# A change to a kernel

A Trainium2 kernel in raw Bass. Each change is traced through the code before it is run; then its result is given, and at the end why.

## The inputs

From the reference program:

~~~python
kernel_name = 'mk_macaron_d1_jaxref_r4_02c34a'
~~~

The reference program's inputs, by name, type and shape:

~~~text
L0_attn_x: float32 [8, 512, 256]
L0_attn_Wq: float32 [256, 256]
L0_attn_Wk: float32 [256, 256]
L0_attn_Wv: float32 [256, 256]
L0_attn_Wb: float32 [256, 4]
L0_attn_qc_w: float32 [256, 4]
L0_attn_kc_w: float32 [256, 4]
L0_attn_vc_w: float32 [256, 4]
L0_attn_fir_s: float32 [4, 64, 3]
L0_attn_fir_l: float32 [4, 64, 31]
L0_attn_gW1: float32 [1280, 128]
L0_attn_gb1: float32 [128]
L0_attn_gW2: float32 [128, 4]
L0_attn_gb2: float32 [4]
L0_attn_temp: float32 [4]
L0_attn_eps_floor: float32 [4, 4]
L0_attn_onorm_w: float32 [64]
L0_attn_Wo: float32 [256, 256]
L0_ffn_w1: float32 [256, 1024]
L0_ffn_b1: float32 [1024]
L0_ffn_w2: float32 [1024, 256]
L0_ffn_b2: float32 [256]
~~~

## The kernel

This version passes the check below. Parts that the changes do not touch are left out, as marked.

~~~python
from contextlib import ExitStack
import concourse.bass as bass
from concourse import mybir
F32 = mybir.dt.float32
F32R = mybir.dt.float32r
ALU = mybir.AluOpType
ACT = mybir.ActivationFunctionType
AX = mybir.AxisListType
SEQS, T, C = 8, 512, 256
P = 128
TILES = T // P
HALVES = C // P
HEADS, D = 4, 64
HID = 1024
KT = HID // P
CHUNK = 32
CPT = P // CHUNK
UNITS = TILES * HEADS
BR = 4
CONV = 4
# ... lines 21 to 26 left out
def macaron_kernel(nc, x, Wq, Wk, Wv, Wb, qc_w, kc_w, vc_w, fir_s, fir_l, gW1, gb1, gW2, gb2,
                   temp, eps_floor, onorm_w, Wo, w1, b1, w2, b2, out):
    ctx = ExitStack()
    with ctx:
        def sb(name, shape, dt=F32):
            return ctx.enter_context(nc.sbuf_tensor(name, shape, dt))
        def sem(name):
            return ctx.enter_context(nc.semaphore(name))
# ... lines 35 to 38 left out
        ident = sb("ident", [P, P])
# ... lines 40 to 44 left out
        wqkv_hi, wqkv_lo = sb("wqkv_hi", [P, 3, HALVES, C], F32R), sb("wqkv_lo", [P, 3, HALVES, C], F32R)
        wo_hi, wo_lo = sb("wo_hi", [P, HALVES, C], F32R), sb("wo_lo", [P, HALVES, C], F32R)
        wh_hi, wh_lo = sb("wh_hi", [P, HALVES, P], F32R), sb("wh_lo", [P, HALVES, P], F32R)
# ... lines 48 to 58 stand in the diff
        floor_b = sb("floor_b", [P, HEADS, BR])
        onorm_col = sb("onorm_col", [P, 1])
        arena = sb("arena", [P, 8, TILES * C])
# ... lines 62 to 73 left out
        sq = arena[:, 5, :].rearrange("p (n t) -> p n t", n=2)
        sq_u = arena[:, 5, :].rearrange("p (u d) -> p u d", u=UNITS)
# ... lines 76 to 81 left out
        xt_hi, xt_lo = sb("xt_hi", [P, HALVES, T], F32R), sb("xt_lo", [P, HALVES, T], F32R)
# ... lines 83 to 89 left out
        qk_fm = sb("qk_fm", [P, HALVES, 2, T])
        v_fm = sb("v_fm", [P, HALVES, T])[:, :, :]
# ... lines 92 to 95 left out
        y_half = v_shift[0:D, 2:4, 32:WIDE]
        l_pair = v_shift[:, 4, 32:WIDE].rearrange("p (u j) -> p u j", j=CHUNK)
# ... lines 98 to 104 stand in the diff
        l_tok = sb("l_tok", [P, UNITS, CHUNK])
        at_tok = sb("at_tok", [P, UNITS, P])
# ... lines 107 to 111 left out
        ms_tok, mx_tok = sb("ms_tok", [P, UNITS + HEADS, BR]), sb("mx_tok", [P, UNITS + HEADS, BR])
        stat_fm = sb("stat_fm", [P, T])
# ... lines 114 to 124 left out
        def stat_row(n):
            return stat_rows[n // 8][:, n % 8, :]
# ... lines 127 to 136 stand in the diff
        emptied = [sem(f"emptied{n}") for n in range(8)]
        STATE = 7
        MERGE = [("y1", (5, 6)), ("x12", (0, 1)), ("t21", (7,)), ("y2", (5, 6)), ("xab", (0, 1))]
        RECUR = [("rec", (5, 6)), ("o", (0, 1) * TILES), ("state", (STATE,))]
        FFN_A = [("upa", (2, 3) + (2,) * (KT - 2)), ("outa", (3, 4))]
        STATS = [("dv_t", (3, 4, 0, 1)), ("gate", (7, 2, 5, 6))]
# ... lines 143 to 156 stand in the diff
        back = [MERGE, RECUR, STATS, STAT, LOGIT, MIX, FFN_C]
        both = [MERGE, RECUR, FFN_A, STATS, LN2, V, STAT, K, LOGIT, FIR, Q, MIX, V_T, FFN_C, L_OFF]
        ORDER = {"head": sum(front + [NEXT], first), "body": sum(both + [NEXT], []),
# ... lines 160 to 165 stand in the diff
                self.mode = mode
                self.i = None if mode == "head" else i
                self.j = 0 if mode == "head" else None if mode == "tail" else i + 1
# ... lines 169 to 187 left out
        def claim(pe, at, what, k=0):
            b, uses, _ = content(at, what, k)
            pe.wait_ge(emptied[b], uses)
            return BANKS[b], filled[b]
        def where(at, what, k=0):
            b, _, _ = content(at, what, k)
            return BANKS[b], filled[b]
        def arrive(eng, at, what, k=0):
            b, _, fills = content(at, what, k)
            eng.wait_ge(filled[b], fills)
            return BANKS[b], emptied[b]
        def copied(eng, at, what, k=0):
            b, uses, _ = content(at, what, k)
            eng.wait_ge(emptied[b], uses + 1)
# ... lines 202 to 223 left out
        silu_made = sem("silu_made")
        v_stored = sem("v_stored")
        v_shifted = sem("v_shifted")
        kq_squared = sem("kq_squared")
# ... lines 228 to 245 left out
        dl_made = sem("dl_made")
        stat_squared = sem("stat_squared")
        stat_used = sem("stat_used")
        max_made = sem("max_made")
        stat_made = sem("stat_made")
        pre_made = sem("pre_made")
        hm_made = sem("hm_made")
        lshift_made = sem("lshift_made")
        exp_made = sem("exp_made")
        mix_made = sem("mix_made")
# ... lines 256 to 258 left out
        norm_made = sem("norm_made")
        passed = sem("passed")
# ... lines 261 to 275 stand in the diff
        block = ctx.enter_context(nc.Block())
        @block.sync
        def _(sp):
            sp.sem_inc(y_stored, 1)
            loads = 0
            def load(dst, src, **kw):
                nonlocal loads
                loads += 1
                sp.dma_start(dst, src, **kw).then_inc(c_loaded, 16)
            def load_x(n):
                src = x_v[n:n + 1] if isinstance(n, int) else x_v[bass.ds(n, 1)]
                sp.dma_start(x_in[:, :, :], src.rearrange("a p t c -> (a p) t c")).then_inc(x_loaded, 16)
# ... lines 288 to 294 left out
            sp.dma_start(wh_st, gW1[0:C, :].rearrange("(k p) n -> p k n", p=P)).then_inc(w_loaded, 16)
# ... lines 296 to 300 left out
            for s in range(CONV):
                rows = slice(32 * s, 32 * s + 32)
                load(taps_l[rows, :, 1:LONG + 1], fir_l.rearrange("h d j -> (h d) j").rearrange("(g c) j -> c g j", c=32))
                load(taps_s[rows, :, 1:SHORT + 1], fir_s.rearrange("h d j -> (h d) j").rearrange("(g c) j -> c g j", c=32))
            rows = gW1[C:C + 3 * BR * D, :].rearrange("(s d) n -> d s n", d=D)
# ... lines 306 to 328 left out
            sp.wait_ge(const_made, CONST_MADE)
            def one_pass(at):
                if at.front:
# ... lines 332 to 335 left out
                    sp.wait_ge(silu_made, 6 * j + 2)
                    sp.dma_start(v_dram.rearrange("h p t -> p h t"), v_fm).then_inc(v_stored, 16)
                    sp.wait_ge(v_stored, 16 * j + 16)
                    for s in range(CONV):
                        sp.dma_start(v_shift[32 * s:32 * s + 32, :, PAD + s:PAD + T],
                                     v_dram.rearrange("h (g c) t -> c (h g) t", c=32)[:, :, 0:T - s]).then_inc(v_shifted, 16)
# ... lines 342 to 366 left out
            sp.wait_ge(y_stored, SEQS * 16 + 1)
        @block.gpsimd
        def _(pool):
            made = 0
            def make(ins):
                nonlocal made
                made += 1
                ins.then_inc(const_made, 1)
                pool.wait_ge(const_made, made)
# ... lines 376 to 379 left out
            make(pool.memset(ident[:, :], 0.0))
            make(pool.affine_select(out=ident[:, :], in_=ident[:, :], compare_op=ALU.not_equal, fill=1.0, base=0,
                                    pattern=[[-1, P]], channel_multiplier=1))
# ... lines 383 to 389 stand in the diff
                make(pool.affine_select(out=low_strict[rows, :], in_=low_strict[rows, :], compare_op=ALU.is_gt, fill=0.0,
                                        base=0, pattern=[[-1, CHUNK]], channel_multiplier=1))
                make(pool.affine_select(out=eye32[rows, :], in_=eye32[rows, :], compare_op=ALU.not_equal, fill=1.0,
                                        base=0, pattern=[[-1, CHUNK]], channel_multiplier=1))
            make(pool.affine_select(out=up_incl[:, :], in_=up_incl[:, :], compare_op=ALU.is_ge, fill=0.0,
                                    base=0, pattern=[[1, P]], channel_multiplier=-1))
# ... lines 396 to 409 stand in the diff
            assert made == CONST_MADE, ("CONST_MADE", made)
            pool.wait_ge(setup_dve, SETUP_FFN)
            def one_pass(at):
                if at.back:
                    pool.wait_ge(y_stored, 16 * at.i + 1)
                    pool.wait_ge(x1_made, 2 * at.i + 2)
                    pool.sem_inc(passed, 1)
                    pool.tensor_copy(x2_tok[:, :, :], x1_tok[:, :, :]).then_inc(x2_begun, 1)
                    pool.wait_ge(x2_begun, at.i + 1)
                if at.front:
# ... lines 420 to 428 left out
                    for k in range(1, CHUNK - 1):
# ... lines 430 to 432 left out
                        pool.tensor_tensor(prod, l_inv[:, k + 1:, k:k + 1].broadcast_to(shape),
                                           l_inv[:, k:k + 1, 0:k].broadcast_to(shape), ALU.mult).then_inc(inverted, 1)
                        n += 1
                        pool.wait_ge(inverted, INV_STEPS * j + n)
                        pool.tensor_tensor(l_inv[:, k + 1:, 0:k], l_inv[:, k + 1:, 0:k], prod, ALU.add).then_inc(inverted, 1)
# ... lines 438 to 440 left out
                    pool.sem_inc(passed, 1)
# ... lines 442 to 444 left out
                    pool.sem_inc(passed, 1)
# ... lines 446 to 449 left out
                    pool.sem_inc(passed, 1)
# ... lines 451 to 459 left out
        def _(act):
            act.wait_ge(ffn_loaded, 4 * 16)
            def root(n, seq):
                act.wait_ge(var_made[n], seq + 1)
                act.activation(std[n], std[n], ACT.Sqrt).then_inc(std_made[n], 1)
            def high(at, n, seq, what):
                for h in range(HALVES):
                    bank, _ = arrive(act, at, what, h)
                    act.activation(xt_hi[:, h, :], bank, ACT.Copy).then_inc(xhi_made[n], 1)
# ... lines 469 to 473 left out
            def out_of(at, what, k, dst, func=ACT.Copy, src=None, **kw):
                bank, read = arrive(act, at, what, k)
                act.activation(dst, bank if src is None else src(bank), func, **kw).then_inc(read, 1)
            def stat_square(at, n):
# ... lines 478 to 482 left out
                src = (dv_tok if n % 2 else f_tok)[:, us, :, :].rearrange("p u s d -> p (u s d)")
                act.activation(sq[:, n % 2, :], src, ACT.Square).then_inc(stat_squared, 1)
            def one_pass(at):
                i, j = at.i, at.j
                def tap(m):
# ... lines 488 to 490 left out
                    act.activation(conv_acc[:, m % 2, :], bank, ACT.Identity,
                                   scale=conv_col[:, KQV[m // 2], m % 2, CONV - 1:CONV]).then_inc(tap_made, 1)
# ... lines 493 to 496 left out
                def gate_gelu(h):
                    act.wait_ge(pre_made, HEADS * i + h + 1)
                    act.activation(pre[:, h, :], pre[:, h, :], ACT.Gelu, bias=gb1_col[:, 0:1]).then_inc(hm_made, 1)
# ... lines 500 to 510 left out
                def du_copy(t):
                    act.wait_ge(du_ready, TILES * i + t + 1)
                    act.activation(du[:, :, :, :], psum[:, 5:7, 0:HALVES * D].rearrange("p a (h d) -> p a h d", h=HALVES),
                                   ACT.Copy).then_inc(du_made, 1)
                def s_copy(t):
                    act.wait_ge(s_ready, (TILES - 1) * i + t + 1)
                    act.activation(s_sb[:, :, :], BANKS[STATE][:, 0:HALVES * D].rearrange("p (h d) -> p h d", h=HALVES),
                                   ACT.Copy).then_inc(s_made, 1)
                def pairs(bank):
                    return bank.rearrange("p (u j) -> p u j", j=CHUNK)
                if at.back:
# ... lines 522 to 526 left out
                    out_of(at, "t21", 0, t_low[32:64, :, :, 0:CHUNK],
                           src=lambda b: b[32:64, :].rearrange("p (g u j) -> p g u j", g=2, j=CHUNK))
# ... lines 529 to 565 left out
                if at.front:
                    high(at, 1, j, "ln2")
                    if not at.back:
                        act.wait_ge(c_loaded, C_LOADED * 16)
# ... lines 570 to 602 stand in the diff
                        out_of(at, "k_t", t, arena[:, 0, 512 * t:512 * t + 512])
                    out_of(at, "hidden", 0, hid_fm[:, :])
                if at.back:
                    act.wait_ge(lshift_made, i + 1)
                    act.activation(lg[:, :, :], lg[:, :, :], ACT.Exp).then_inc(exp_made, 1)
# ... lines 608 to 619 stand in the diff
                    act.wait_ge(onrm_made, i + 1)
                    act.activation(onrm[:, :], onrm[:, :], ACT.Sqrt).then_inc(oroot_made, 1)
                if at.front:
                    act.wait_ge(qnrm_made, j + 1)
                    act.activation(nrm[:, 1, :], nrm[:, 1, :], ACT.Sqrt).then_inc(qroot_made, 1)
                if at.back:
                    high(at, 3, i, "mix_t")
                if at.front:
# ... lines 628 to 632 left out
                    for t in range(TILES):
                        out_of(at, "f_t", t, f_tok[:, HEADS * t:HEADS * t + HEADS, :, :],
                               src=lambda k: k.rearrange("p (u s d) -> p u s d", s=2, d=D))
# ... lines 636 to 651 left out
                if at.mode == "head":
                    act.wait_ge(setup_dve, SETUP_DVE)
            every_pass(act, one_pass)
        def product3(pe, dst, a_hi, a_lo, b_hi, b_lo, first, last, **kw):
            pe.matmul(dst, a_hi, b_hi, start=first, stop=False, **kw)
            pe.matmul(dst, a_hi, b_lo, start=False, stop=False, **kw)
            return pe.matmul(dst, a_lo, b_hi, start=False, stop=last, **kw)
        @block.tensor
        def _(pe):
            pe.wait_ge(const_made, IDENT_MADE)
            def gate_sums(at):
                pe.wait_ge(const_made, CONST_MADE)
                pe.wait_ge(c_loaded, C_LOADED * 16)
                bank, full = claim(pe, at, "sums", 0)
                for n, pair in enumerate(((0, 1), (1, 0), (2, 3))):
                    for half, b in enumerate(pair):
                        last = pe.matmul(bank[:, P * n:P * n + P], mean_sel[:, half, :], stat_row(3 * b), start=(half == 0),
                                         stop=(half == 1))
                last.then_inc(full, 1)
                bank, full = claim(pe, at, "sums", 1)
# ... lines 672 to 678 stand in the diff
                bank, full = claim(pe, at, what, k)
                for n in range(4):
                    last = pe.transpose(bank[:, P * n:P * n + P], src(n), ident[:, :])
                last.then_inc(full, 1)
# ... lines 683 to 686 left out
            def to_tok(at, what, src):
                for t in range(2):
                    turn(at, what, t, lambda n: src(n % 2)[:, P * (2 * t + n // 2):P * (2 * t + n // 2) + P])
# ... lines 690 to 693 left out
            def ffn_step(at, f, seq, n):
                kind, m, k = STEPS[n]
                up, outs = ("upa", "outa") if f == 0 else ("upc", "outc")
                if kind == "up":
                    bank, full = claim(pe, at, up, m) if k == 0 else where(at, up, m)
# ... lines 699 to 706 left out
                    if k == HALVES - 1:
                        last.then_inc(full, 1)
                else:
                    if k == 0:
                        pe.wait_ge(h_split[f], KT * seq + m + 1)
                    bank, full = claim(pe, at, outs, k) if m == 0 else where(at, outs, k)
# ... lines 713 to 716 left out
                    if m == KT - 1:
                        last.then_inc(full, 1)
# ... lines 719 to 726 left out
            def merge(at):
# ... lines 728 to 731 left out
                pe.sem_inc(passed, 1)
                for u in range(UNITS):
                    for q in range(2):
                        rows = slice(D * q + 32, D * q + 64)
# ... lines 736 to 745 left out
                for u in range(UNITS):
                    for q in (1, 0):
                        rows = slice(D * q, D * q + 32)
# ... lines 749 to 771 left out
                for u in range(UNITS):
                    if u % 8 == 0:
                        copied(pe, at, "y2", u // 8)
                        pe.sem_inc(passed, 1)
# ... lines 776 to 782 left out
            def tile_step(at, t):
# ... lines 784 to 787 left out
                pe.sem_inc(passed, 1)
                if t > 0:
                    pe.wait_ge(s_made, (TILES - 1) * i + t)
                    pe.wait_ge(du_made, TILES * i + t)
                    pe.sem_inc(passed, 1)
# ... lines 793 to 800 left out
                    pe.sem_inc(passed, 1)
                for h, p, half, part, cols in by_head:
                    src = rhs_tok[:, p, half, :] if t > 0 else c1v[:, 0, h, :]
# ... lines 804 to 811 left out
                pe.sem_inc(passed, 1)
# ... lines 813 to 824 left out
            def projection(at, what, m, which):
                bank, full = claim(pe, at, what, m)
                cols = slice(P * m, P * m + P)
                for k in range(HALVES):
                    last = product3(pe, bank, wqkv_hi[:, which, k, cols], wqkv_lo[:, which, k, cols], xt_hi[:, k, :],
                                    xt_lo[:, k, :], k == 0, k == HALVES - 1)
                last.then_inc(full, 1)
            def gate_f(at, h):
                bank, _ = claim(pe, at, "gate", h)
                pe.matmul(bank, gate_w[:, h % 2, :], f_fm[:, h, :], start=True, stop=False)
# ... lines 835 to 860 stand in the diff
                        for b in range(2):
                            rows = slice(D * b, D * b + D)
                            last = pe.matmul(grams[b][0][32 * c:32 * c + 32, 32 * u:32 * u + 32], qk_fm[rows, half, 0, cols],
# ... lines 864 to 888 stand in the diff
                for n in range(4):
                    t, half = 2 * r + n // 2, n % 2
                    toks = slice(P * t, P * t + P)
                    for p in range(2):
                        rows = slice(D * p, D * p + D)
                        last = pe.matmul(banks[p][0][:, P * n:P * n + P], qk_fm[rows, half, 0, toks], qk_fm[rows, half, 1, toks],
                                         start=True, stop=True)
                        if n == 3:
                            last.then_inc(banks[p][1], 1)
            def off_diagonal(at, what):
                banks = [claim(pe, at, what, p) for p in range(2)]
                pe.sem_inc(passed, 1)
                wide = what == "lhalf"
                for u in range(UNITS // 2):
                    t, half = u // HALVES, u % HALVES
                    for q in (1,) if wide else (0, 1):
# ... lines 905 to 907 left out
                        for p in range(2):
                            rows = slice(D * p, D * p + D)
# ... lines 910 to 913 left out
            def firs(at, a, slots):
                fir = [claim(pe, at, "fir", 2 * a + p) if slots[0] == 0 else where(at, "fir", 2 * a + p) for p in range(2)]
                for n in slots:
                    for p in range(2):
                        for g in range(2):
                            col = D * (1 - p if n else p) + 32 * g
                            group = 2 * (2 * a + p) + g
                            at_t = 4 * (n - 1) if n else PAD
                            last = pe.matmul(fir[p][0][col:col + 32, :], fir_w[:, group, n - 1 if n else TAPG, :],
                                             v_shift[:, group, at_t:at_t + T], start=(n < 2), stop=(n in (0, TAPG)))
                        if n == TAPG:
                            last.then_inc(fir[p][1], 1)
            def one_pass(at):
# ... lines 927 to 934 left out
                else:
                    turn_rows(at, "first", xn_made[0], j + 1)
                    pe.wait_ge(setup_dve, SETUP_FFN)
# ... lines 938 to 952 left out
                if at.front:
                    copied(pe, at, "ln2", 0)
                    copied(pe, at, "ln2", 1)
                    if not at.back:
                        pe.wait_ge(setup_dve, SETUP_LARGE)
                    projection(at, "v", 0, 2)
# ... lines 959 to 983 stand in the diff
                                        k == 0, k == HALVES - 1)
                    last.then_inc(full, 1)
                if at.back:
                    bank, full = claim(pe, at, "logit")
                    for h in range(HEADS):
                        pe.wait_ge(hm_made, HEADS * i + h + 1)
                        last = pe.matmul(bank[32 * h:32 * h + 32, :], w2g_pad[:, h % 2, :], pre[:, h, :],
                                         start=True, stop=True)
                    last.then_inc(full, 1)
# ... lines 993 to 995 left out
                if at.back:
                    copied(pe, at, "logit")
# ... lines 998 to 1014 stand in the diff
                    for b in range(2):
                        bank, full = claim(pe, at, "wo", b)
                        for t in (2 * b, 2 * b + 1):
                            for k in range(HALVES):
                                rows = slice(P * t, P * t + P)
                                last = product3(pe, bank[:, C * (t % 2):C * (t % 2) + C], xt_hi[:, k, rows], xt_lo[:, k, rows],
                                                wo_hi[:, k, :], wo_lo[:, k, :], k == 0, k == HALVES - 1)
                        last.then_inc(full, 1)
                if at.front:
                    firs(at, 1, range(7, 9))
                    to_tok(at, "v_t", lambda h: v_fm[:, h, :])
# ... lines 1026 to 1031 stand in the diff
                    turn_rows(at, "ln3", xn_made[2], i + 1)
                    for n in range(attend_at):
                        ffn_step(at, 1, i, n)
# ... lines 1035 to 1055 left out
        def _(dve):
            setup = 0
            def step(ins):
                nonlocal setup
                setup += 1
                ins.then_inc(setup_dve, 1)
            def settle():
                dve.wait_ge(setup_dve, setup)
            def split_weights(hi, lo, staged):
                dims = (slice(None),) * len(hi.shape)
                step(dve.tensor_copy(hi[dims], staged))
                settle()
                step(dve.tensor_tensor(lo[dims], staged, hi[dims].bitcast(F32), ALU.subtract))
            def fir_weights(s):
                rows = slice(32 * s, 32 * s + 32)
# ... lines 1071 to 1076 left out
            def small_weights():
# ... lines 1078 to 1080 left out
                settle()
                step(dve.tensor_tensor(gbt_col[:, :], gb2_col[:, :], tinv_col[:, :], ALU.mult))
                step(dve.tensor_scalar(floor_b[:, :, :], floor_b[:, :, :], 1e-7, 0.1, ALU.max, ALU.min))
# ... lines 1084 to 1089 stand in the diff
                                       ALU.add))
# ... lines 1091 to 1101 stand in the diff
                i, j = at.i, at.j
                links = at.count(lambda m: DVE_STEPS[m])
                n = 0
                def link(ins):
                    nonlocal n
                    n += 1
                    ins.then_inc(dve_step, 1)
                    dve.wait_ge(dve_step, links + n)
                def stats(k, src):
# ... lines 1111 to 1113 left out
                    dve.sem_inc(passed, 1)
# ... lines 1115 to 1117 left out
                    dve.tensor_scalar(std[k], mv[k][:, :, 1], 1e-5, None, ALU.add).then_inc(var_made[k], 1)
# ... lines 1119 to 1125 left out
                def low(k, seq, what):
                    for h in range(HALVES):
                        bank, read = arrive(dve, at, what, h)
                        dve.wait_ge(xhi_made[k], 2 * seq + h + 1)
                        ins = dve.tensor_tensor(xt_lo[:, h, :], bank, xt_hi[:, h, :].bitcast(F32), ALU.subtract)
                        if k > 0:
                            ins.then_inc(read, 1)
# ... lines 1133 to 1137 left out
                def split(f, seq, m):
                    copied(dve, at, ("upa", "upc")[f], m)
                    if m >= RING:
                        dve.wait_ge(h_used[f], (KT - 1) * seq + m - RING + 1)
# ... lines 1142 to 1232 left out
                else:
# ... lines 1234 to 1242 left out
                    for m in range(KT):
# ... lines 1244 to 1249 left out
                        elif m == 3:
                            dve.wait_ge(const_made, CONST_MADE)
                            dve.wait_ge(c_loaded, C_LOADED * 16)
# ... lines 1253 to 1282 left out
                def hidden(h):
# ... lines 1284 to 1287 left out
                def attend(r):
                    for p in range(2):
                        bank, read = arrive(dve, at, f"at{r}", p)
# ... lines 1291 to 1302 stand in the diff
                    link(dve.tensor_tensor(c1[:, :], rows_tok[:, 1, :], inv[:, 0, :], ALU.mult))
                    link(dve.scalar_tensor_tensor(out=c2n[:, :], in0=c1[:, :], scalar=-1.0, in1=inv[:, 0, :],
                                                  op0=ALU.mult, op1=ALU.mult))
                    for b in range(2):
                        bank, read = arrive(dve, at, "gram", b)
                        shape = [P, UNITS // 2, CHUNK]
                        link(dve.tensor_tensor(l_tok[:, b::2, :], bank[:, 0:UNITS // 2 * CHUNK].rearrange("p (u j) -> p u j", j=CHUNK),
                                               c2n[:, b::2].unsqueeze(2).broadcast_to(shape), ALU.mult))
                        dve.sem_inc(read, 1)
# ... lines 1312 to 1321 stand in the diff
                    dve.reciprocal(inv[:, 1, :], nrm[:, 1, :])
                def off_diagonal(what):
                    for p in range(2):
                        bank, read = arrive(dve, at, what, p)
                        if what == "lhalf":
                            dve.tensor_tensor(l_half[:, :, p::2, :], bank[D:P, :].rearrange("p (g u j) -> p g u j", g=2, j=D),
                                              c2n[D:P, :].rearrange("p (g u) -> p g u", g=2)[:, :, p::2].unsqueeze(3)
                                              .broadcast_to([D, 2, UNITS // 4, D]), ALU.mult).then_inc(read, 1)
                        else:
                            dve.tensor_tensor(l_pair[:, p::2, :], bank[:, 0:UNITS // 2 * CHUNK].rearrange("p (u j) -> p u j", j=CHUNK),
                                              c2n[:, p::2].unsqueeze(2).broadcast_to([P, UNITS // 2, CHUNK]),
                                              ALU.mult).then_inc(read, 1)
                if at.front:
# ... lines 1335 to 1341 stand in the diff
                        conv(m)
                if at.back:
# ... lines 1344 to 1349 left out
                if at.back:
# ... lines 1351 to 1355 left out
                    dve.tensor_tensor(lg[:, :, :], lg[:, :, :], per_row(lmax[:, :], BR), ALU.subtract).then_inc(lshift_made, 1)
# ... lines 1357 to 1360 left out
                    rows = lg[:, :, :].rearrange("p (t h) b -> p t (h b)", t=TILES)
# ... lines 1362 to 1366 left out
                    for src, s in ((f_tok, 0), (dv_tok, 2)):
                        link(dve.tensor_tensor(src[:, :, :, :], src[:, :, :, :],
# ... lines 1369 to 1374 stand in the diff
                    dve.tensor_scalar(onrm[:, :], oss[:, :], 1.0 / D, 1e-5, ALU.mult, ALU.add).then_inc(onrm_made, 1)
                    dve.wait_ge(oroot_made, i + 1)
# ... lines 1377 to 1384 stand in the diff
                if at.next:
                    dve.wait_ge(x_loaded, 16 * j + 32)
# ... lines 1387 to 1402 left out
                    normalise(0, j + 1, x_in)
                if at.back:
# ... lines 1405 to 1410 stand in the diff
                    attend(1)
                if at.back:
# ... lines 1413 to 1443 left out
~~~

## The check

Each version is built for the chip and then run in the instruction-level simulator with its race detector on. The run must end, and the outputs must be finite and agree with the reference within bounds. A version can fail by a data race, a semaphore race, a deadlock, NaN or inf, wrong values, a read of memory that it has not written, or a refusal by the build. The simulator fills memory that was never written with NaN and refuses most reads of bytes that still belong to an earlier tile.

## Change 1, to the kernel above

~~~diff
--- before.py
+++ after.py
@@ -48,11 +48,11 @@
         b1_col = sb("b1_col", [P, KT])
         b2_half = sb("b2_half", [P, C])
         wb_pad = sb("wb_pad", [P, HALVES, 32])
+        wb_hi, wb_lo = sb("wb_hi", [P, HALVES, 32], F32R), sb("wb_lo", [P, HALVES, 32], F32R)
         conv_col = sb("conv_col", [P, 3, HALVES, CONV])
         fir_w = sb("fir_w", [P, GROUPS, TAPG + 1, 32])
         gate_w = sb("gate_w", [P, 3, P])
-        gate_st = sb("gate_st", [2 * 32, HEADS, P])
-        kq_sel = sb("kq_sel", [P, HALVES, 32])
+        gate_st = sb("gate_st", [P, 2, P])
         gb1_col = sb("gb1_col", [P, 1])
         w2g_pad = sb("w2g_pad", [P, 2, 32])
         temp_col, tinv_col, gb2_col, gbt_col = (sb(n, [P, 1]) for n in ("temp_col", "tinv_col", "gb2_col", "gbt_col"))
@@ -98,7 +98,7 @@
         y_pair = v_shift[:, 5, 32:WIDE].rearrange("p (u j) -> p u j", j=CHUNK)
         t_low = v_shift[:, 6:8, 32:WIDE].rearrange("p g (u j) -> p g u j", j=D)
         f_fm = sb("f_fm", [P, HEADS, T])
-        rows_fm = sb("rows_fm", [96, T])
+        beta_fm = sb("beta_fm", [32, T])
         rows_tok = sb("rows_tok", [P, 3, UNITS])
         nrm, inv = sb("nrm", [P, 2, UNITS]), sb("inv", [P, 2, UNITS])
         c1, c2n = sb("c1", [P, UNITS]), sb("c2n", [P, UNITS])
@@ -127,10 +127,11 @@
         taps_l = f_fm[:, 0, 0:GROUPS * (LONG + 1)].rearrange("p (g n) -> p g n", g=GROUPS)
         taps_s = f_fm[:, 1, 0:GROUPS * CONV].rearrange("p (g n) -> p g n", g=GROUPS)
         at_flat = at_tok[:, :, :].rearrange("p u i -> p (u i)")
-        stat_sel = at_flat[0:D, 0:4 * BR * 2 * 32].rearrange("p (b m) -> p b m", m=2 * 32)
+        q_sq = at_flat[:, 0:TILES * C].rearrange("p (u d) -> p u d", u=UNITS)
+        stat_sel = at_flat[0:D, 0:4 * BR * P].rearrange("p (b m) -> p b m", m=P)
         mean_sel = v_fm[0:D, 1, 0:2 * P].rearrange("p (a m) -> p a m", a=2)
-        stat_all = v_fm[0:2 * 32, 1, 2 * P:4 * P].rearrange("p (a m) -> p a m", a=2)
-        head_mask = qk_fm[0:2 * 32, 0, 0, 0:HEADS]
+        stat_all = v_fm[:, 1, 2 * P:4 * P].rearrange("p (a m) -> p a m", a=2)
+        head_mask = qk_fm[:, 0, 0, 0:HEADS]
         psum = ctx.enter_context(nc.psum_tensor("psum", [P, 8, 512], F32))
         BANKS = [psum[:, n, :] for n in range(8)]
         filled = [sem(f"filled{n}") for n in range(8)]
@@ -143,14 +144,14 @@
         LN2 = [("ln2", (4, 0))]
         V = [("v", (1, 3))]
         STAT = [("stat", (4,))]
-        K = [("k", (0, 1)), ("rows", (3,)), ("gram", (0, 1)), ("rows_t", (3,)), ("q", (4, 7)), ("k_t", (2, 5)), ("hidden", (3,))]
-        LOGIT = [("logit", (6,)), ("logit_t", (6,))]
+        K = [("k", (0, 1)), ("beta", (4,)), ("q", (3, 7)), ("beta_t", (4,)), ("k_t", (0, 1)), ("gram", (5, 6)), ("hidden", (2,))]
+        LOGIT = [("logit", (4,)), ("logit_t", (4,))]
         FIR = [("fir", (0, 1, 2, 5))]
-        Q = [("rows_q", (3,)), ("rows_qt", (6,)), ("at0", (4, 7))]
-        MIX = [("mix_t", (0, 1)), ("wo", (3, 6))]
-        V_T = [("v_t", (0, 1)), ("f_t", (2, 5, 4, 7)), ("lhalf", (0, 1))]
-        FFN_C = [("ln3", (3, 6)), ("upc", (2, 3) * (KT // 2)), ("outc", (5, 6))]
-        L_OFF = [("at1", (4, 7)), ("lpair", (0, 1))]
+        Q = [("q_t", (3, 7))]
+        MIX = [("mix_t", (6, 4)), ("wo", (0, 1))]
+        V_T = [("v_t", (3, 7)), ("f_t", (2, 5, 6, 4)), ("at0", (0, 1)), ("lhalf", (3, 7))]
+        FFN_C = [("ln3", (6, 4)), ("upc", (2, 4) * (KT // 2)), ("outc", (5, 6))]
+        L_OFF = [("at1", (0, 1)), ("lpair", (3, 7))]
         NEXT = [("next", (0, 1))]
         first = [("next", (2, 6)), ("upa", (2, 0) * (KT // 2)), ("outa", (3, 4)), ("sums", (5, 1))]
         front = [LN2, V, K, FIR, Q, V_T, L_OFF]
@@ -160,6 +161,7 @@
                  "last": sum(both, []), "tail": sum(back, [])}
         ORDER = {m: [(w, k, b) for w, bs in o for k, b in enumerate(bs)] for m, o in ORDER.items()}
         QUIET = ("rec", "state")
+        STAT_HEADS = ((0, 1, 2, 3), (2, 3, 0, 1))
         KQV = (2, 0, 1)
         class Pass:
             def __init__(self, mode, i=None):
@@ -261,15 +263,15 @@
         dve_step = sem("dve_step")
         INV_STEPS = 2 * (CHUNK - 2) + 2
         T_LOADS = CPT + 2 * (CPT - 1)
-        DVE_STEPS = {"head": 48, "body": 81, "last": 76, "tail": 38}
-        CONST_MADE, C_LOADED, SETUP_DVE = 57, 57, 30
+        DVE_STEPS = {"head": 49, "body": 82, "last": 77, "tail": 38}
+        CONST_MADE, C_LOADED, SETUP_DVE = 60, 57, 36
         ZEROED, IDENT_MADE = 5, 7
-        SETUP_FFN, SETUP_LARGE = 5, 24
+        SETUP_FFN, SETUP_LARGE = 5, 26
         x_v = x.rearrange("b (t p) c -> b p t c", p=P)
         out_v = out.rearrange("b (t p) c -> b p t c", p=P)
         def every_pass(eng, one_pass):
             one_pass(Pass("head"))
-            with eng.Fori(0, SEQS - 2) as i:
+            for i in range(SEQS - 2):
                 one_pass(Pass("body", i))
             one_pass(Pass("last", SEQS - 2))
             one_pass(Pass("tail", SEQS - 1))
@@ -383,7 +385,7 @@
             assert made == IDENT_MADE
             for t, v in ((low_strict[:, :], 1.0), (up_incl[:, :], 1.0), (eye32[:, :], 0.0), (x_t[:, :, :], 0.0),
                          (stat_sel, 0.0), (mean_sel, 0.0), (head_mask, 0.0), (v_shift[:, :, :], 0.0),
-                         (kq_sel[:, :, :], 0.0), (ms_tok[:, :, :], 0.0), (mx_tok[:, :, :], 0.0)):
+                         (ms_tok[:, :, :], 0.0), (mx_tok[:, :, :], 0.0)):
                 make(pool.memset(t, v))
             for c in range(CPT):
                 rows = slice(32 * c, 32 * c + 32)
@@ -396,14 +398,13 @@
             for half in range(2):
                 part = slice(D * half, D * half + D)
                 make(pool.memset(mean_sel[:, half, part], 1.0 / D))
-                for hh in range(HALVES):
-                    make(pool.memset(kq_sel[part, hh, 2 * hh + half:2 * hh + half + 1], 1.0))
             for par in range(2):
                 for st in range(2):
                     for slot in range(BR):
-                        rows = stat_sel[:, BR * (2 * par + st) + slot, 32 * st:32 * st + BR * HEADS]
-                        make(pool.memset(rows.rearrange("d (h s) -> d h s", s=BR)[:, :, slot:slot + 1], 1.0))
-            for n in range(2):
+                        rows = stat_sel[:, BR * (2 * par + st) + slot, D * st:D * st + D].rearrange("d (g m) -> d g m", g=2)
+                        make(pool.memset(rows[:, :, 0:BR * HEADS].rearrange("d g (h s) -> d g h s", s=BR)[:, :, :, slot:slot + 1],
+                                         1.0))
+            for n in range(4):
                 for slot in range(BR):
                     make(pool.affine_select(out=head_mask, in_=head_mask, compare_op=ALU.not_equal, fill=1.0,
                                             base=-(32 * n + slot), pattern=[[-BR, HEADS]], channel_multiplier=1))
@@ -570,33 +571,29 @@
                     tap(0)
                 if at.back:
                     bank, read = arrive(act, at, "stat")
-                    act.activation(stat_fm[32:64, :], bank[32:64, :], ACT.Copy)
-                    act.activation(stat_fm[0:32, :], bank[0:32, :], ACT.Sqrt, scale=1.0 / D).then_inc(read, 1)
+                    act.activation(stat_fm[D:P, :], bank[D:P, :], ACT.Copy)
+                    act.activation(stat_fm[0:D, :], bank[0:D, :], ACT.Sqrt, scale=1.0 / D).then_inc(read, 1)
                 if at.front:
                     tap(1)
                     silu(0)
                     tap(2)
                     silu(1)
                     tap(3)
+                    out_of(at, "beta", 0, beta_fm[:, :], ACT.Sigmoid, src=lambda b: b[0:32, :])
                     silu(2)
                     silu(3)
-                    act.wait_ge(silu_made, 6 * j + 4)
-                    for h in range(HALVES):
-                        act.activation(sq[:, h, :], qk_fm[:, h, 0, :], ACT.Square).then_inc(kq_squared, 1)
-                    rows, read = arrive(act, at, "rows")
-                    act.activation(rows_fm[0:32, :], rows[0:32, :], ACT.Copy)
-                    act.activation(rows_fm[32:64, :], rows[32:64, :], ACT.Sigmoid).then_inc(read, 1)
+                    for t in range(2):
+                        bank, _ = arrive(act, at, "k_t", t)
+                        act.activation(sq[:, t, :], bank, ACT.Square).then_inc(kq_squared, 1)
                     act.wait_ge(nrm_made, j + 1)
                     act.activation(nrm[:, 0, :], nrm[:, 0, :], ACT.Sqrt).then_inc(kqroot_made, 1)
                     tap(4)
                 if at.back:
-                    gate_gelu(0)
-                    gate_gelu(1)
+                    for h in range(HEADS):
+                        gate_gelu(h)
                 if at.front:
                     tap(5)
                 if at.back:
-                    gate_gelu(2)
-                    gate_gelu(3)
                     out_of(at, "logit", 0, lg_fm[:, :], ACT.Identity, bias=gbt_col[:, 0:1], scale=tinv_col[:, 0:1])
                 if at.front:
                     for t in range(2):
@@ -608,12 +605,13 @@
                 if at.front:
                     silu(4)
                     silu(5)
-                    act.wait_ge(silu_made, 6 * j + 6)
-                    for h in range(HALVES):
-                        act.activation(sq[:, h, :], qk_fm[:, h, 1, :], ACT.Square).then_inc(kq_squared, 1)
                     for h in range(2):
                         out_of(at, "fir", h, f_fm[:, h, :])
-                    out_of(at, "rows_q", 0, rows_fm[64:96, :], src=lambda b: b[64:96, :])
+                    for t in range(2):
+                        bank, read = arrive(act, at, "q_t", t)
+                        act.activation(at_flat[:, 512 * t:512 * t + 512], bank, ACT.Square).then_inc(kq_squared, 1)
+                        act.wait_ge(kq_squared, 4 * j + 3 + t)
+                        act.sem_inc(read, 1)
                 if at.back:
                     act.wait_ge(mix_made, i + 1)
                     act.activation(sq_u, f_tok[:, :, 0, :], ACT.Square).then_inc(mix_squared, 1)
@@ -672,7 +670,7 @@
                 for par in range(2):
                     slots = (1, 0, 2, 3) if par else (0, 1, 2, 3)
                     for n in range(2 * BR):
-                        last = pe.matmul(bank[0:64, P * par:P * par + P], stat_sel[:, 2 * BR * par + n, :],
+                        last = pe.matmul(bank[:, P * par:P * par + P], stat_sel[:, 2 * BR * par + n, :],
                                          stat_row(3 * slots[n % BR] + 1 + n // BR), start=(n == 0), stop=(n == 2 * BR - 1))
                 last.then_inc(full, 1)
             def turn(at, what, k, src):
@@ -835,26 +833,31 @@
             def gate_d(at, h):
                 bank, _ = where(at, "gate", h)
                 pe.matmul(bank, gate_w[:, 2, :], dv_fm[h], start=False, stop=False)
-            def gate_stats(at, h):
-                bank, full = where(at, "gate", h)
-                pe.matmul(bank, gate_st[:, h, :], stat_fm[0:64, :], start=False, stop=True).then_inc(full, 1)
-            def k_rows(at):
-                j = at.j
-                bank, full = claim(pe, at, "rows")
+            def gate_stats(at):
+                for s, heads in enumerate(STAT_HEADS):
+                    for g, h in enumerate(heads):
+                        bank, full = where(at, "gate", h)
+                        last = pe.matmul(bank, gate_st[32 * g:32 * g + 32, s, :], stat_fm[32 * g:32 * g + 32, :],
+                                         start=False, stop=(s == 1))
+                        if s == 1:
+                            last.then_inc(full, 1)
+            def beta(at):
+                bank, full = claim(pe, at, "beta")
                 for k in range(HALVES):
-                    for n, part in enumerate((xt_hi, xt_lo)):
-                        pe.matmul(bank[32:64, :], wb_pad[:, k, :], part[:, k, :].bitcast(F32), start=(k + n == 0),
-                                  stop=(k + n == 2))
-                for h in range(HALVES):
-                    pe.wait_ge(kq_squared, 4 * j + h + 1)
-                    last = pe.matmul(bank[0:32, :], kq_sel[:, h, :], sq[:, h, :], start=(h == 0), stop=(h == 1),
-                                     skip_group_check=True)
+                    last = product3(pe, bank[0:32, :], wb_hi[:, k, :], wb_lo[:, k, :], xt_hi[:, k, :], xt_lo[:, k, :],
+                                    k == 0, k == HALVES - 1)
                 last.then_inc(full, 1)
+            def beta_turn(at):
+                copied(pe, at, "beta")
+                bank, full = claim(pe, at, "beta_t")
+                pe.sem_inc(passed, 1)
+                for t in range(TILES):
+                    last = pe.transpose(bank[:, 32 * t:32 * t + 32], beta_fm[:, P * t:P * t + P], ident[0:32, 0:32])
+                last.then_inc(full, 1)
+            def k_products(at):
                 grams = [claim(pe, at, "gram", b) for b in range(2)]
                 pe.sem_inc(passed, 1)
                 for u in range(UNITS // 2):
-                    if u == UNITS // 4:
-                        projection(at, "q", 0, 1)
                     t, half = u // HALVES, u % HALVES
                     for c in range(CPT):
                         cols = slice(P * t + CHUNK * c, P * t + CHUNK * c + CHUNK)
@@ -864,25 +867,6 @@
                                              qk_fm[rows, half, 0, cols], start=True, stop=True)
                             if u == UNITS // 2 - 1 and c == CPT - 1:
                                 last.then_inc(grams[b][1], 1)
-                copied(pe, at, "rows")
-                bank, full = claim(pe, at, "rows_t")
-                pe.sem_inc(passed, 1)
-                for t in range(TILES):
-                    last = pe.transpose(bank[:, 64 * t:64 * t + 64], rows_fm[0:64, P * t:P * t + P], ident[0:64, 0:64])
-                last.then_inc(full, 1)
-            def q_rows(at):
-                bank, full = claim(pe, at, "rows_q")
-                for h in range(HALVES):
-                    pe.wait_ge(kq_squared, 4 * at.j + 2 + h + 1)
-                    last = pe.matmul(bank[64:96, :], kq_sel[:, h, :], sq[:, h, :], start=(h == 0), stop=(h == 1))
-                last.then_inc(full, 1)
-            def q_rows_turn(at):
-                copied(pe, at, "rows_q")
-                bank, full = claim(pe, at, "rows_qt")
-                pe.sem_inc(passed, 1)
-                for t in range(TILES):
-                    last = pe.transpose(bank[:, 32 * t:32 * t + 32], rows_fm[64:96, P * t:P * t + P], ident[64:96, 64:96])
-                last.then_inc(full, 1)
             def attend(at, r):
                 banks = [claim(pe, at, f"at{r}", p) for p in range(2)]
                 pe.sem_inc(passed, 1)
@@ -959,25 +943,27 @@
                 if at.back:
                     pe.wait_ge(max_made, i + 1)
                     bank, full = claim(pe, at, "stat")
-                    for n, src in enumerate((ms_tok, mx_tok)):
-                        src = src[:, :, :].rearrange("p u s -> p (u s)")
-                        for t in range(TILES):
+                    for t in range(TILES):
+                        for n, src in enumerate((ms_tok, ms_tok, mx_tok, mx_tok)):
+                            src = src[:, :, :].rearrange("p u s -> p (u s)")
                             last = pe.matmul(bank[32 * n:32 * n + 32, P * t:P * t + P],
                                              src[:, BR * HEADS * t:BR * HEADS * t + 32], ident[:, :], start=True, stop=True)
                     last.then_inc(full, 1)
                 if at.front:
                     projection(at, "v", 1, 2)
-                    for m in range(2):
-                        projection(at, "k", m, 0)
+                    projection(at, "k", 0, 0)
+                    beta(at)
+                    projection(at, "k", 1, 0)
                 if at.back:
                     pe.wait_ge(stat_made, i + 1)
-                    for h in range(HEADS):
-                        gate_stats(at, h)
-                if at.front:
-                    k_rows(at)
+                    gate_stats(at)
+                if at.front:
+                    projection(at, "q", 0, 1)
+                    beta_turn(at)
+                    pe.wait_ge(silu_made, 6 * j + 4)
+                    to_tok(at, "k_t", lambda h: qk_fm[:, h, 0, :])
+                    k_products(at)
                     projection(at, "q", 1, 1)
-                    to_tok(at, "k_t", lambda h: qk_fm[:, h, 0, :])
-                if at.front:
                     bank, full = claim(pe, at, "hidden")
                     for k in range(HALVES):
                         last = product3(pe, bank, wh_hi[:, k, :], wh_lo[:, k, :], xt_hi[:, k, :], xt_lo[:, k, :],
@@ -998,17 +984,15 @@
                     turn(at, "logit_t", 0, lambda t: lg_fm[:, P * t:P * t + P])
                 if at.front:
                     firs(at, 0, range(1, 9))
-                    q_rows(at)
                     pe.wait_ge(silu_made, 6 * j + 6)
-                    attend(at, 0)
-                    q_rows_turn(at)
-                    firs(at, 1, range(0, 5))
+                    to_tok(at, "q_t", lambda h: qk_fm[:, h, 1, :])
+                    firs(at, 1, range(0, 6))
                 if at.back:
                     pe.wait_ge(norm_made, i + 1)
                     for h in range(HALVES):
                         turn(at, "mix_t", h, lambda t: xn_tok[:, t, P * h:P * h + P])
                 if at.front:
-                    firs(at, 1, range(5, 7))
+                    firs(at, 1, range(6, 7))
                 if at.back:
                     copied(pe, at, "mix_t", 0)
                     copied(pe, at, "mix_t", 1)
@@ -1026,6 +1010,7 @@
                     copied(pe, at, "fir", HEADS - 1)
                     for t in range(TILES):
                         turn(at, "f_t", t, lambda h: f_fm[:, h, P * t:P * t + P])
+                    attend(at, 0)
                     off_diagonal(at, "lhalf")
                 attend_at, pair_at, next_at = 8, 18, len(STEPS) - 4
                 if at.back:
@@ -1084,6 +1069,7 @@
                 step(dve.tensor_scalar(wo_st, wo_st, onorm_col[:, 0:1], None, ALU.mult))
                 settle()
                 split_weights(wo_hi, wo_lo, wo_st)
+                split_weights(wb_hi, wb_lo, wb_pad[:, :, :])
             def gate_weights(at):
                 bank, read = arrive(dve, at, "sums", 0)
                 step(dve.tensor_tensor(gate_w[:, :, :], gate_w[:, :, :], bank[:, 0:3 * P].rearrange("p (b n) -> p b n", b=3),
@@ -1091,11 +1077,15 @@
                 settle()
                 dve.sem_inc(read, 1)
                 bank, read = arrive(dve, at, "sums", 1)
-                step(dve.tensor_copy(stat_all, bank[0:64, 0:2 * P].rearrange("p (b n) -> p b n", b=2)))
+                step(dve.tensor_copy(stat_all, bank[:, 0:2 * P].rearrange("p (b n) -> p b n", b=2)))
                 settle()
                 dve.sem_inc(read, 1)
-                for h in range(HEADS):
-                    step(dve.tensor_scalar(gate_st[:, h, :], stat_all[:, h % 2, :], head_mask[:, h:h + 1], None, ALU.mult))
+                for g in range(4):
+                    rows = slice(32 * g, 32 * g + 32)
+                    for s in range(2):
+                        h = STAT_HEADS[s][g]
+                        step(dve.tensor_scalar(gate_st[rows, s, :], stat_all[rows, h % 2, :], head_mask[rows, h:h + 1], None,
+                                               ALU.mult))
             for bank in emptied:
                 dve.sem_inc(bank, 1)
             def one_pass(at):
@@ -1291,12 +1281,12 @@
                         dve.tensor_tensor(at_tok[:, 8 * r + p:8 * r + 8:2, :], bank.rearrange("p (n i) -> p n i", n=4),
                                           up_incl[:, :].unsqueeze(1).broadcast_to([P, 4, P]), ALU.mult).then_inc(read, 1)
                 def k_rows():
-                    bank, read = arrive(dve, at, "rows_t")
-                    for r in range(2):
-                        ins = dve.tensor_copy(rows_tok[:, r, :].rearrange("p (t h) -> p t h", t=TILES),
-                                              bank[:, 0:TILES * 64].rearrange("p (t r h) -> p t r h", t=TILES, r=2)[:, :, r, 0:HEADS])
-                    link(ins)
+                    bank, read = arrive(dve, at, "beta_t")
+                    link(dve.tensor_copy(rows_tok[:, 1, :].rearrange("p (t h) -> p t h", t=TILES),
+                                         bank[:, 0:TILES * 32].rearrange("p (t h) -> p t h", t=TILES)[:, :, 0:HEADS]))
                     dve.sem_inc(read, 1)
+                    dve.wait_ge(kq_squared, 4 * j + 2)
+                    link(dve.tensor_reduce(rows_tok[:, 0, :], sq_u, AX.X, ALU.add))
                     dve.tensor_scalar(nrm[:, 0, :], rows_tok[:, 0, :], 1e-6, None, ALU.add).then_inc(nrm_made, 1)
                     dve.wait_ge(kqroot_made, j + 1)
                     link(dve.reciprocal(inv[:, 0, :], nrm[:, 0, :]))
@@ -1312,10 +1302,8 @@
                     dve.tensor_tensor(l_tok[:, :, :], l_tok[:, :, :],
                                       low_strict[:, :].unsqueeze(1).broadcast_to([P, UNITS, CHUNK]), ALU.mult).then_inc(l_made, 1)
                 def q_rows():
-                    bank, read = arrive(dve, at, "rows_qt")
-                    link(dve.tensor_copy(rows_tok[:, 2, :].rearrange("p (t h) -> p t h", t=TILES),
-                                         bank[:, 0:TILES * 32].rearrange("p (t h) -> p t h", t=TILES)[:, :, 0:HEADS]))
-                    dve.sem_inc(read, 1)
+                    dve.wait_ge(kq_squared, 4 * j + 4)
+                    link(dve.tensor_reduce(rows_tok[:, 2, :], q_sq, AX.X, ALU.add))
                     dve.tensor_scalar(nrm[:, 1, :], rows_tok[:, 2, :], 1e-6, None, ALU.add).then_inc(qnrm_made, 1)
                 def q_inverse():
                     dve.wait_ge(qroot_made, j + 1)
@@ -1335,7 +1323,7 @@
                     conv(0)
                 if at.back:
                     copied(dve, at, "stat")
-                    link(dve.tensor_scalar(stat_fm[0:32, :], stat_fm[0:32, :], 1e-4, None, ALU.max))
+                    link(dve.tensor_scalar(stat_fm[0:D, :], stat_fm[0:D, :], 1e-4, None, ALU.max))
                     dve.sem_inc(stat_made, 1)
                 if at.front:
                     for m in range(1, 4):
@@ -1369,6 +1357,8 @@
                                                mix_w[:, :, s:s + 2].unsqueeze(3).broadcast_to([P, UNITS, 2, D]), ALU.mult))
                     link(dve.tensor_tensor(f_tok[:, :, :, :], f_tok[:, :, :, :], dv_tok[:, :, :, :], ALU.add))
                     dve.tensor_tensor(f_tok[:, :, 0, :], f_tok[:, :, 0, :], f_tok[:, :, 1, :], ALU.add).then_inc(mix_made, 1)
+                if at.front:
+                    q_rows()
                 if at.back:
                     dve.wait_ge(mix_squared, i + 1)
                     link(dve.tensor_reduce(oss[:, :], sq_u, AX.X, ALU.add))
@@ -1377,8 +1367,6 @@
                     link(dve.reciprocal(oinv[:, :], onrm[:, :]))
                     dve.tensor_tensor(xn_u, f_tok[:, :, 0, :], per_row(oinv[:, :], D), ALU.mult).then_inc(norm_made, 1)
                 if at.front:
-                    q_rows()
-                    attend(0)
                     q_inverse()
                 if at.back:
                     low(3, i, "mix_t")
@@ -1405,6 +1393,7 @@
                     split(1, i, 2)
                 if at.front:
                     off_diagonal("lhalf")
+                    attend(0)
                 if at.back:
                     split(1, i, 3)
                 if at.front:
~~~

### Trace

1. Hunks in order.
- Buffers: new `wb_hi, wb_lo`; `gate_st` becomes [128,2,128]; `kq_sel` goes; `rows_fm` becomes `beta_fm` [32,512].
- Views: `q_sq` on `at_flat`; `stat_sel`, `stat_all` and `head_mask` widen to four 32-row groups.
- Banks: K, LOGIT, Q, MIX, V_T, FFN_C and L_OFF are reassigned; `at0` moves behind `f_t`.
- `STAT_HEADS` is added; counts change; `Fori` becomes a Python loop.
- Pool: masks and selectors.
- ACT: wider stat evacuation, Sigmoid for beta, squares taken from transposed k and q banks, gelu order.
- PE: row-packed `gate_stats`, `beta`, `beta_turn`, `k_products`, `q_t`, later `attend(0)`.
- DVE: weight split, `gate_st` per group, free-axis reductions, moved `q_rows` and `attend(0)`.

2. Counts. Pool loses the `kq_sel` memset and four fills (-5), and `for n in range(4)` adds two groups of four (+8): 57+3=60, as `CONST_MADE` says. DVE setup gains two for the wb split and four for eight `gate_st` products instead of four: 30+6=36. `SETUP_LARGE` gains the two of the split: 26. `k_rows` has one more link (beta copy, then reduce) and `q_rows` still one: 49, 82, 77, with tail 38 unchanged. These agree.

3. Does PE claim each bank in `ORDER`'s order? A mismatch would wait for an evacuation that never comes. For the body pass, from the front on:
- bank 0: ln2[1], k0, k_t0, fir0, wo0, at0, at1, next.
- bank 1: v0, k1, k_t1, fir1, wo1, at0, at1, next.
- bank 2: gate[1], hidden, fir2, f_t0, upc.
- bank 3: v1, q0, q_t0, v_t0, lhalf, lpair.
- bank 4: ln2[0], stat, beta, beta_t, logit, logit_t, mix_t1, f_t3, ln3, upc.
- bank 5: gate[2], gram0, fir3, f_t1, outc.
- bank 6: gate[3], gram1, mix_t0, f_t2, ln3, outc.
- bank 7: gate[0], q1, q_t1, v_t1, lhalf, lpair.

The printed PE calls follow these sequences. `attend(at, 0)` now stands between `f_t` and `lhalf`, as V_T lists it.

4. Can the new dependencies close a cycle?
- `beta` claims bank 4 after `stat`. ACT empties `stat` between `tap(0)` and `tap(1)`, before it needs beta.
- ACT takes beta after `tap(3)`, before `silu(2)`. PE issues `beta` before `k` 1, so it is available.
- `k_t` claims banks 0 and 1 after the k projections. DVE runs `conv(2)` and `conv(3)` before its k rows; PE also waits `silu_made` at 6j+4.
- ACT then waits `nrm_made`. DVE supplies it after `beta_t` and `kq_squared >= 4j+2`, neither of which depends on that root.
- The grams need gate banks 5 and 6, which are evacuated in DVE lines left out; their position cannot be checked here.

For q: DVE emits `mix_made` before `q_rows`, and ACT does the `q_t` squares before waiting on `mix_made`. PE turns q after `firs(at, 0, ...)`, whose output ACT takes first. No cycle appears.

DVE does `off_diagonal("lhalf")` before `attend(0)`, while PE produces them the other way round. They use separate banks (3,7 and 0,1), and PE needs no evacuation of `at0` to issue `lhalf`. `at1` then waits for `attend(0)`, which DVE reaches before `split(1, i, 3)`. That closes the reversal.

5. `kq_squared` values: pass 0 gives 1,2 for k and 3,4 for q; pass 3 gives 13 to 16; pass 7 gives 29 to 32. DVE waits 4j+2 and 4j+4. ACT waits 4j+3+t before `act.sem_inc(read, 1)`, so a q bank is freed only after its square has completed. All increments are ACT's.

6. Does `q_sq` trample live data? `at_flat` holds 16*128=2048 words; q squares use 0:1024, units 0 to 7 of `at_tok`. In a body pass the recurrence of sequence i reads those units on PE before PE issues `q_t`. The Trainium skill's TensorE page says matmuls complete in program order, so `filled` from the last transpose covers those reads. DVE's `link` on the `q_sq` reduction waits for completion before `attend(0)` overwrites the units. In the head, `stat_sel` fills 16*128=2048 words exactly, and its PE reads precede `q_t` too.

7. `sq` for k: ACT writes after `stat`, whose production followed DVE's `max_made`. DVE's linked reduction ends before `nrm_made`. The later mix square waits `mix_made`, from DVE after that reduction. This reuse is ordered.

8. Numbers. `turn` lays each bank as (tile, half, 128), so both banks give u=4*tile+head with 64 words each. The sum of squares therefore lands at `rows_tok[:, 0, u]`, matching beta's `(t h)` layout. Each beta transpose is [32,128] to [128,32], with four blocks at 32t; the first four columns are kept.

9. `gate_stats`: groups 0,1 hold ms and groups 2,3 hold mx. Step 0 gives heads 0,1 their ms and heads 2,3 their mx; step 1 gives heads 2,3 ms and heads 0,1 mx. Every head gets both exactly once. `head_mask` has ones at p=32n+4h+slot for n=0..3, matching the replicated selector. `stat_fm[0:D]` takes Sqrt and the floor, `D:P` takes Copy, matching n=0,1 and 2,3 of the stat matmuls.

Is there a bank conflict? s=0,g=2 writes bank 5 from rows 64:96; s=1,g=0 writes bank 5 from rows 0:32. Nothing but PE queue order separates them. The Trainium skill's PSUM page says two TensorE writes from different row tiles into one bank and quadrant can collide. The rotation puts three other head banks between some pairs, but only one (bank 6) between these two. The g=0 matmul of s=1 reuses the row group of s=0,g=0, started about two issue intervals before g=2, so only the tail could overlap. On the chip this stays an exposure; whether the simulator counts two accesses of one in-order engine as unordered is not shown. It remains the principal doubt.

10. Legality and first writes. `wb_hi` and `wb_lo` are written by the rounded copy and subtraction; PE waits `SETUP_LARGE` in the head before projections. The beta product writes partitions 0:32 from F32R pairs. Row starts 0,32,64,96 are allowed by the skill's TensorE page. DVE group slices share a start partition with their pointer scalar. `stat_all` now writes all 128 rows before the masked products, after `settle()`. SBUF use falls slightly: gate -1024, `kq_sel` -256, wb +512 bytes per partition.

11. Unrolling passes integer i; `load_x` accepts `isinstance(n, int)`, and "last" already builds a Pass from an integer.

12. Counts, bank sequences, layouts and reuses agree. The riskiest new access is the row-packed accumulation into the gate banks, ordered only by the PE queue; next is `q_sq` over `at_tok`, closed by `filled` from the in-order transposes and by the linked reduction. A pass is the likelier forecast; a PSUM conflict is the main alternative.

Verdict before the run: it passes the check (chance of passing: 66 in 100).

### Result

The version failed with a data race.

~~~text
PsumBankConflict: PSUM bank conflict (core 0): PE WRITE(psum) and the earlier PE WRITE(psum) both use PSUM bank 5, partitions 0-31, and nothing orders them: the earlier instruction is PE instruction #887 and engine PE is only synchronized with PE instructions through #860. PSUM collision: two Tensor Engine matmuls from different row tiles (stationary operands at SBUF partitions 64 and 0, tiling mode 32x128) write the same PSUM bank quadrant (partitions 0-127 and 0-127) without ordering. The PE array runs different row tiles of one tiling mode concurrently; on trn2 this is NRT error 1004 (PSUM_COLLISION) at 4 or more fp32 columns per matmul and silently wrong sums at 1-2 columns.
Prior Instruction I-4660 :  PE Matmult out=[dt.float32@psum_set+2560:[[4096, 128], [1, 512]]] in=[dt.float32@stat_fm_set+32768:[[512, 32], [1, 512]], dt.float32@gate_st_set+16384:[[256, 32], [1, 128]]] start_tensor_calc=False stop_tensor_calc=False tile_size=(32, 128) tile_position=(64, 0) 
Current Instruction I-4662 :  PE Matmult out=[dt.float32@psum_set+2560:[[4096, 128], [1, 512]]] in=[dt.float32@stat_fm_set:[[512, 32], [1, 512]], dt.float32@gate_st_set+128:[[256, 32], [1, 128]]] start_tensor_calc=False stop_tensor_calc=True tile_size=(32, 128) tile_position=(0, 0)  update:S[filled5]++1
~~~

## Trying a fix

Step 9 already found this fault. I-4660 is the s=0, g=2 matmul of `gate_stats` (rows from 64), and I-4662 is s=1, g=0 (row 0); both write bank 5 for head 2. PE is synchronized only through #860, and the earlier write is #887. All four heads repeat the pattern, so step 1 must wait for step 0.

~~~diff
--- before.py
+++ after.py
@@ -260,4 +260,5 @@
         oroot_made = sem("oroot_made")
         norm_made = sem("norm_made")
+        gate_halved = sem("gate_halved")
         passed = sem("passed")
         dve_step = sem("dve_step")
@@ -836,4 +837,7 @@
             def gate_stats(at):
                 for s, heads in enumerate(STAT_HEADS):
+                    if s == 1:
+                        last.then_inc(gate_halved, 1)
+                        pe.wait_ge(gate_halved, at.i + 1)
                     for g, h in enumerate(heads):
                         bank, full = where(at, "gate", h)
~~~

The last matmul of step 0 raises `gate_halved` on completion, and matmuls complete in program order, so the wait for `at.i + 1` covers all four row groups before any bank is written from another one. The count rises once per back pass, from 1 to 8, and no other engine uses it, so no cycle arises. The remaining risks are one more semaphore and faults later in the body pass, such as the gram banks, whose gate evacuations are left out. Chance of passing: 75 in 100.

The patched version passed the check.

The pass confirms that the missing order inside `gate_stats` was the only thing the check refused here; the patched version was not run on a chip. The patch cures the fault: PE waits for real completion of step 0, and the row-packed layout stays. It gives up the overlap between the two steps, while the four strips inside each step may still run together. The printed lines show no other place to mend.

## Why change 1 failed

The rule is on the Trainium skill's PSUM page: TensorE writes from different row tiles of one tiling mode into one bank and quadrant may not be in flight together, and software has to order them. PE queue order is not enough. The earlier kernel was protected because it put a single `gate_st[:, h, :]` matmul, from row 0, into each gate bank. A chip would be harmed by an overlap: error 1004 at these 512 columns.

The trace in hindsight. Step 9 found the right pair, banks and rows, and cited the right rule, then set it aside. It wrote that "only the tail could overlap" and that "whether the simulator counts two accesses of one in-order engine as unordered is not shown". The first is a timing estimate without support, and any overlap collides. The second answers nothing: row-tile ordering is left to software, so the lack of a wait between the `for s` trips was decisive. In-order completion of matmuls, used in step 6, does not stop two row tiles from running at once; the TensorE page describes exactly that concurrency. It does let the patched version wait on the last matmul of the first trip alone.

Step 12 then counted the access as "ordered only by the PE queue" and still forecast a pass. The bank sequence 7, 2, 5, 6, 5, 6, 7, 2 shows that all four banks repeat with no wait between; step 9 worked out only bank 5. The counts in step 2 (60, 36, 26) and the byte changes in step 10 recount correctly.

To carry over. When a change packs small-K matmuls by row strip, list bank and start row for each in issue order; two different strips of one tiling mode writing one bank and quadrant need a completion wait or an explicit drain between them, because PE queue order does not separate such row tiles.
